# A change to a kernel

A Trainium2 kernel in raw Bass for eight cores. Each change is traced through the code before it is run; then its result is given, and at the end why.

## The inputs

From the reference program:

~~~python
kernel_name = 'mk_prb_d1_jaxref_2048_74f4a0'
def setup_inputs(seed: int = 0):
    np.random.seed(seed)
    _w = jnp.asarray
    def _L0_attn_setup():
        import jax, jax.numpy as jnp
        import numpy as np
        EPS = 1.1920929e-07
        def _rms(x):
            return x * jax.lax.rsqrt(jnp.mean(x * x, axis=-1, keepdims=True) + EPS)
        key = jax.random.key(seed)
        k0, k1, k2, k3 = jax.random.split(key, 4)
        B, S, D, DFF = (4, 2048, 2048, 8192)
        x = jax.random.normal(k0, (B, S, D), dtype=jnp.float32)
        w_qkv = jax.random.normal(k1, (3 * D, D), dtype=jnp.float32) * 0.02
        w_swiglu = jax.random.normal(k2, (2 * DFF, D), dtype=jnp.float32) * 0.02
        w_out = jax.random.normal(k3, (D, DFF), dtype=jnp.float32) * 0.02
        return {'x': x, 'w_qkv': w_qkv, 'w_swiglu': w_swiglu, 'w_out': w_out}
    _L0_attn_in = _L0_attn_setup()
    def _L0_ffn_setup():
        import jax, jax.numpy as jnp
        import numpy as np
        HIDDEN = 2048
        INTER = 8192
        SCALE = 64.0
        def fwht(x):
            orig_shape = x.shape
            n = orig_shape[-1]
            x = x.reshape(-1, n)
            h = 1
            while h < n:
                x = x.reshape(-1, n // (2 * h), 2, h)
                a, b = (x[:, :, 0, :], x[:, :, 1, :])
                x = jnp.stack([a + b, a - b], axis=2).reshape(-1, n)
                h *= 2
            return (x / jnp.sqrt(jnp.asarray(n, x.dtype))).reshape(orig_shape)
        key = jax.random.key(seed)
        ks = jax.random.split(key, 8)
        inp = jax.random.normal(ks[0], (4, 2048, HIDDEN), dtype=jnp.float32)
        SU_ug = jnp.where(jax.random.bernoulli(ks[1], 0.5, (HIDDEN,)), 1.0, -1.0).astype(jnp.float32)
        SU_dp = jnp.where(jax.random.bernoulli(ks[2], 0.5, (INTER,)), 1.0, -1.0).astype(jnp.float32)
        Wscale_ug = jax.random.uniform(ks[3], (2 * INTER,), jnp.float32, 0.5, 1.5)
        Wscale_dp = jax.random.uniform(ks[4], (HIDDEN,), jnp.float32, 0.5, 1.5)
        W_up = jax.random.normal(ks[5], (INTER, HIDDEN), dtype=jnp.float32) * 0.02
        W_gate = jax.random.normal(ks[6], (INTER, HIDDEN), dtype=jnp.float32) * 0.02
        W_down = jax.random.normal(ks[7], (HIDDEN, INTER), dtype=jnp.float32) * 0.02
        return {'input': inp, 'SU_ug': SU_ug, 'SU_dp': SU_dp, 'Wscale_ug': Wscale_ug, 'Wscale_dp': Wscale_dp, 'W_up': W_up, 'W_gate': W_gate, 'W_down': W_down}
    _L0_ffn_in = _L0_ffn_setup()
    _d = {
        "L0_attn_x": _L0_attn_in["x"],
        "L0_attn_w_qkv": _L0_attn_in["w_qkv"],
        "L0_attn_w_swiglu": _L0_attn_in["w_swiglu"],
        "L0_attn_w_out": _L0_attn_in["w_out"],
        "L0_ffn_SU_ug": _L0_ffn_in["SU_ug"],
        "L0_ffn_SU_dp": _L0_ffn_in["SU_dp"],
        "L0_ffn_Wscale_ug": _L0_ffn_in["Wscale_ug"],
        "L0_ffn_Wscale_dp": _L0_ffn_in["Wscale_dp"],
        "L0_ffn_W_up": _L0_ffn_in["W_up"],
        "L0_ffn_W_gate": _L0_ffn_in["W_gate"],
        "L0_ffn_W_down": _L0_ffn_in["W_down"],
    }
    _x0 = _d["L0_attn_x"]
    _d["L0_attn_x"] = jax.random.normal(jax.random.fold_in(jax.random.key(seed), 1), (2, 8192, 2048), dtype=_x0.dtype)
    del _x0
    return _d
~~~

## The kernel

This version passes the check below. Parts that the changes do not touch are left out, as marked.

~~~python
import numpy as np
import ml_dtypes
import concourse.bass as bass
import concourse.mybir as mybir
from contextlib import ExitStack
from concourse.bass_utils import run_bass_kernel_spmd
F32 = mybir.dt.float32
BF16 = mybir.dt.bfloat16
AF = mybir.ActivationFunctionType
ALU = mybir.AluOpType
D = 2048
T = 2048
NT = 4
TTK = 512
KCH = 16
NB = 48
NO = 16
# ... lines 18 to 27 left out
class Prog:
    def __init__(self, nc, es):
# ... lines 30 to 42 left out
        self.wdT = ap("wdT", [128, 128, 1024], F32, kind=inp)
# ... lines 44 to 52 left out
        self.xq_sp = ap("xq_sp", [NT, 128, KCH, TTK], BF16, kind=mid)
# ... lines 54 to 56 left out
        self.res_sp = ap("res_sp", [16, 128, T], F32, kind=mid)
        self.proj_sp = ap("proj_sp", [16, 128, T], F32, kind=mid)
        self.wdm_sp = ap("wdm_sp", [16, 128, 64 * 128], F32, kind=mid)
# ... lines 60 to 64 left out
        self.cmsk = sb("cmsk", [128, 4], F32)
# ... lines 66 to 73 left out
        self.bank = [es.enter_context(nc.psum_tensor(f"bank{i}", [128, TTK], F32)) for i in range(8)]
    def place(self, name, off, shape, dt):
        return self.nc.alloc_sbuf_tensor_at(name, shape, dt, offset=self.base + int(off))
    def at(self, name, kb, shape, dt):
        return self.place(name, (128 + kb) * KB, shape, dt)
    def sem(self, name):
        return self.es.enter_context(self.nc.semaphore(name))
    def sems(self, name, n):
        return [self.sem(f"{name}{i}") for i in range(n)]
    def w0(self, kc, c0, n):
        a = c0 // 512 * 8192 + kc * 512 + c0 % 512
        return self.big[:, a:a + n]
# ... lines 86 to 91 stand in the diff
        s = g.sem
        self.c_in = g.sems("f_c_in", 8)
        self.on_dv = s("f_on_dv")
        self.c_dv = s("f_c_dv")
        self.w_in = g.sems("f_w_in", 8)
        self.fm_in, self.tm_in = g.sems("f_fm_in", 5), g.sems("f_tm_in", 2)
# ... lines 98 to 103 stand in the diff
        self.os_dv, self.os_ac, self.ov_dv = s("o_os_dv"), s("o_os_ac"), s("o_ov_dv")
        self.odg_dv, self.ob_pe, self.ob_ac, self.os_st = s("o_dg_dv"), s("o_b_pe"), s("o_b_ac"), s("o_s_st")
        self.oxq_dv, self.oxq_st = s("o_xq_dv"), s("o_xq_st")
        self.rx_in, self.rx_dv, self.rx_st = g.sems("o_rx_in", 2), s("o_rx_dv"), g.sems("o_rx_st", 2)
        at = g.at
        self.xt = [at(f"f_xt{i}", 4 * i, [128, D], BF16) for i in range(2)]
        self.bco = at("f_bco", 8, [128, 512], F32)
        self.ot = [at(f"f_ot{i}", 10 + 2 * i, [128, TTK], F32) for i in range(2)]
        self.odg = at("f_odg", 10, [128, 640], F32)
        self.eye = at("f_eye", 14, [128, 128], F32)
        self.dg = at("f_dg", 14.5, [128, 128], F32)
        self.ones = at("f_ones", 15, [128, 128], F32)
        self.s0 = at("f_s0", 15.5, [128, 128], F32)
        self.acc_w = at("f_acc_w", 16, [128, D], F32)
        self.acc_kv = at("f_acc_kv", 24, [128, D], F32)
        self.xc = [at(f"f_xc{i}", 32 + 4 * i, [128, D], BF16) for i in range(5)]
        self.w = [at(f"f_w{i}", 52 + 4 * i, [128, D], BF16) for i in range(3)]
# ... lines 121 to 129 stand in the diff
        self.td = at("f_td", 74.5, [128, 16], F32)
# ... lines 131 to 152 stand in the diff
                q.wait_ge(self.st_dv, 4 * (b - 1))
            q.dma_start(out=self.xt[b % 2][:, :], in_=g.xf_tm[b]).then_inc(self.tm_in[b % 2], 16)
        def weight(i):
            half, c = divmod(i, 4)
            q.dma_start(out=g.big[:, 8192 * i:8192 * i + 8192], in_=g.wqkvT[1 + half, c]
                        ).then_inc(self.w_in[i], 16)
        tm(0)
        fm(0)
# ... lines 161 to 185 stand in the diff
    def sync(self, s):
        g = self.g
        def rx_load(o, i):
            n = 4 * o + i
            if n >= 2:
                s.wait_ge(self.rx_st[n % 2], 16 * (n // 2))
            s.dma_start(out=self.rx[n % 2][:, :], in_=g.xo_fm[o][:, 512 * i:512 * i + 512]
                        ).then_inc(self.rx_in[n % 2], 16)
        s.dma_start(out=self.eye[:, :], in_=g.eye[:, :]).then_inc(self.c_in[7], 16)
        s.dma_start(out=g.h128sb[:, :], in_=g.h128in[:, :]).then_inc(self.c_in[0], 16)
        s.dma_start(out=g.cmsk[:, :], in_=g.cmask[:, :]).then_inc(self.c_in[1], 16)
        s.dma_start(out=self.sudp[:, :], in_=g.su_dp2[:, :]).then_inc(self.c_in[2], 16)
        s.dma_start(out=g.suug[:, :], in_=g.su_ug2[:, :]).then_inc(self.c_in[3], 16)
# ... lines 199 to 275 stand in the diff
            s.wait_ge(self.st_dv, 4 * b + 3)
            s.activation(self.sm(b, 4), self.sm(b, 2), AF.Ln).then_inc(self.sm_ac, 1)
            s.wait_ge(self.sm_ac, 2 * b + 1)
            s.activation(self.sm(b, 5), self.sm(b, 4), AF.Exp, scale=-0.5).then_inc(self.sm_ac, 1)
        def own_scale(o):
            a = 5 * o
            s.wait_ge(self.os_dv, 4 * (o + 1))
            s.activation(self.os[:, 4:5], self.os[:, 2:3], AF.Ln).then_inc(self.os_ac, 1)
            s.activation(self.os[:, 5:6], self.os[:, 3:4], AF.Ln).then_inc(self.os_ac, 1)
            s.wait_ge(self.os_ac, a + 2)
# ... lines 286 to 310 stand in the diff
            s.activation(self.sm(b, 11), self.sm(b, 10), AF.Ln, scale=1.0 / D,
                         bias=self.sm(b, 3)).then_inc(self.sg_ac, 1)
# ... lines 313 to 327 stand in the diff
                    s.wait_ge(self.rx_dv, 8 * o)
                s.copy(self.bco[:, :], self.ps_b[:, :]).then_inc(self.ob_ac, 1)
# ... lines 330 to 332 left out
                s.copy(self.s0[:, :], self.ps_b[:, 0:128]).then_inc(self.ob_ac, 1)
    def vector(self, v):
        g = self.g
        def stats(b):
            v.wait_ge(self.tm_in[b % 2], 16 * (b // 2 + 1))
            for c in range(4):
                m = v.bn_stats(self.bn[:, 6 * c:6 * c + 6], self.xt[b % 2][:, 512 * c:512 * c + 512])
            m.then_inc(self.st_dv, 1)
            v.wait_ge(self.st_dv, 4 * b + 1)
            v.bn_aggr(self.sm(b, 0, 2), self.bn[:, 0:24]).then_inc(self.st_dv, 1)
            v.wait_ge(self.st_dv, 4 * b + 2)
            v.tensor_scalar(self.sm(b, 2), self.sm(b, 1), 1.0 + EPS_RMS, EPS_RMS * EPS_LN,
                            ALU.mult, ALU.add).then_inc(self.st_dv, 1)
            v.wait_ge(self.st_dv, 4 * b + 3)
            v.tensor_single_scalar(self.sm(b, 3), self.sm(b, 2), EPS_RMS, ALU.mult
                                   ).then_inc(self.st_dv, 1)
            if b >= 1:
                v.wait_ge(self.mb_pe, b)
            v.tensor_scalar_mul(self.dg[:, :], self.eye[:, :], self.sm(b, 0)).then_inc(self.dg_dv, 1)
        def centre(b):
# ... lines 353 to 359 stand in the diff
            for c in range(4):
                m = v.bn_stats(self.bn[:, 24 + 6 * c:30 + 6 * c], self.xo[:, 512 * c:512 * c + 512])
            m.then_inc(self.os_dv, 1)
            v.wait_ge(self.os_dv, 4 * o + 1)
            v.bn_aggr(self.os[:, 0:2], self.bn[:, 24:48]).then_inc(self.os_dv, 1)
            v.wait_ge(self.os_dv, 4 * o + 2)
            v.tensor_scalar(self.os[:, 2:3], self.os[:, 1:2], 1.0 + EPS_RMS, EPS_RMS * EPS_LN,
                            ALU.mult, ALU.add).then_inc(self.os_dv, 1)
            v.tensor_single_scalar(self.os[:, 3:4], self.os[:, 1:2], EPS_LN, ALU.add
                                   ).then_inc(self.os_dv, 1)
        def own_rows(o):
            v.wait_ge(self.os_ac, 5 * (o + 1))
            v.tensor_mul(self.os[:, 7:8], self.os[:, 0:1], self.os[:, 6:7]).then_inc(self.ov_dv, 1)
            v.tensor_single_scalar(self.os[:, 8:9], self.os[:, 11:12], 1.0, ALU.add
                                   ).then_inc(self.ov_dv, 1)
            v.tensor_mul(self.os[:, 9:10], self.os[:, 0:1], self.os[:, 11:12]).then_inc(self.ov_dv, 1)
# ... lines 376 to 378 left out
            for r in range(5):
                v.tensor_scalar_mul(self.odg[:, 128 * r:128 * r + 128], self.eye[:, :],
                                    self.os[:, 6 + r:7 + r]).then_inc(self.odg_dv, 1)
        def bcast(r):
            return self.bco[:, 128 * r:128 * r + 128].unsqueeze(1).to_broadcast([128, 4, 128])
        def own_xq(o):
            v.wait_ge(self.ofm_in, 16 * (o + 1))
            v.wait_ge(self.ob_ac, 2 * (o + 1))
            for i in range(4):
# ... lines 388 to 390 left out
                v.tensor_mul(t, x, bcast(0)).then_inc(self.oxq_dv, 1)
                v.wait_ge(self.oxq_dv, 2 * n + 1)
                v.tensor_sub(x, t, bcast(1)).then_inc(self.oxq_dv, 1)
        def own_res(o, i):
            n = 4 * o + i
            v.wait_ge(self.rx_in[n % 2], 16 * (n // 2 + 1))
            x = self.rx[n % 2][:, :].rearrange("p (k t) -> p k t", k=4)
            v.tensor_mul(x, x, bcast(2)).then_inc(self.rx_dv, 1)
            v.wait_ge(self.rx_dv, 2 * n + 1)
            v.tensor_sub(x, x, bcast(3)).then_inc(self.rx_dv, 1)
        def consts():
            v.memset(g.onesm[:, :], 1.0)
            v.memset(g.onesf[:, :], 1.0)
            v.memset(g.eps[:, 0:1], EPS_RMS)
            v.memset(g.eps[:, 1:2], 1e-6)
            v.wait_ge(self.c_in[4], 16)
            v.tensor_single_scalar(g.combu[:, :], self.tu[:, :], 64.0, ALU.mult).then_inc(self.c_dv, 1)
            v.wait_ge(self.c_in[2], 16)
            v.wait_ge(self.c_dv, 1)
            v.tensor_mul(g.combu[:, :], g.combu[:, :], self.sudp[:, :]).then_inc(self.c_dv, 1)
            v.wait_ge(self.c_in[5], 16)
            v.tensor_single_scalar(g.combg[:, :], self.tg[:, :], 64.0, ALU.mult).then_inc(self.c_dv, 1)
            v.wait_ge(self.c_in[6], 16)
# ... lines 414 to 423 stand in the diff
                                   ).then_inc(self.v_dv, 1)
            v.wait_ge(self.v_dv, n + 1)
            acc = self.acc_kv[:, 512 * c:512 * c + 512]
            if b == 0:
                v.tensor_copy(acc, self.wv[n % 2][:, :]).then_inc(self.a_dv, 1)
            else:
                v.tensor_add(acc, acc, self.wv[n % 2][:, :]).then_inc(self.a_dv, 1)
        def weights(b):
# ... lines 432 to 437 stand in the diff
        v.wait_ge(self.c_in[7], 16)
# ... lines 439 to 448 stand in the diff
                centre(b + 1)
            if first is not None:
# ... lines 451 to 465 stand in the diff
    return 32 * t + 16 + j
def gq(t, j):
# ... lines 468 to 470 left out
class Own:
    def __init__(self, g, f):
        self.g, self.f = g, f
        s = g.sem
        self.xq_in = g.sems("w_xq_in", 4)
        self.wq_in = g.sems("w_wq_in", 4)
        self.c_pe, self.cp_ac, self.sq_ac = s("w_c_pe"), s("w_cp_ac"), s("w_sq_ac")
# ... lines 478 to 481 left out
        self.r_st, self.r_in = g.sems("w_r_st", 2), s("w_r_in")
        self.z_dv, self.z_ac, self.y_dv, self.y_st = s("w_z_dv"), s("w_z_ac"), s("w_y_dv"), g.sems("w_y_st", 2)
        at = g.at
        self.slot = [at(f"w_slot{i}", 16 * i, [128, KCH * TTK], BF16) for i in range(2)]
        self.kb = at("w_kb", 32, [128, KCH * TTK], BF16)
# ... lines 487 to 498 left out
        self.ps_v = [g.bank[4], g.bank[5], g.bank[2]]
# ... lines 500 to 514 left out
    def sync(self, s):
        g, f = self.g, self.f
        def tile(t, dst, sem):
            s.dma_start(out=dst[:, :], in_=g.xq_sp[t].rearrange("p k t -> p (k t)")).then_inc(sem, 16)
# ... lines 519 to 522 left out
        s.wait_ge(f.oxq_st, 16 * NO)
        s.wait_ge(f.rx_st[0], 16 * 2 * NO)
        s.wait_ge(f.rx_st[1], 16 * 2 * NO)
        s.wait_ge(f.st_dv, 4 * NB)
        s.wait_ge(f.cen_dv, NB)
# ... lines 528 to 558 left out
    def tensor(self, pe):
        g, f = self.g, self.f
        def sums(n):
            j = n % KCH
            pe.wait_ge(self.sq_ac, n + 1)
# ... lines 564 to 567 left out
        def carries():
            pe.wait_ge(f.aw_dv, NB)
            pe.wait_ge(f.a_dv, 4 * NB)
# ... lines 571 to 574 left out
        def normed(n, w, x, bank):
            if n >= 3:
                pe.wait_ge(self.cp_ac, n - 2)
                pe.wait_ge(self.sq_ac, n - 2)
# ... lines 579 to 581 left out
        for t in range(NT):
            pe.wait_ge(self.xq_in[t % 2], 16 * (t // 2 + 1))
            for j in range(KCH):
                n = 16 * t + j
                if n == 0:
                    pe.wait_ge(f.e_ac, 4 * NB)
# ... lines 588 to 592 left out
            for j in range(KCH):
                n = 16 * t + j
                if n == 0:
                    pe.wait_ge(f.v_dv, 4 * NB)
# ... lines 597 to 624 left out
    def sigma(self, s, i):
# ... lines 626 to 628 left out
        s.activation(self.sig[:, :], self.ps_s[:, :], AF.Ln, scale=1.0 / D,
                     bias=self.g.eps[:, 0:1]).then_inc(self.sg_ac, 1)
# ... lines 631 to 635 left out
    def scalar(self, s):
# ... lines 637 to 643 left out
        def ratio(t, j):
            n = 16 * t + j
            s.wait_ge(self.sc_dv, 2 * (n + 1))
            s.copy(self.g.carry[:, j:j + 1], self.wc[n % 2][:, TTK - 1:TTK]).then_inc(self.rc_ac, 1)
            s.copy(self.g.carry[:, 16 + j:17 + j], self.kvc[n % 2][:, TTK - 1:TTK]).then_inc(self.rc_ac, 1)
            s.wait_ge(self.rc_ac, 4 * n + 1)
            s.activation(self.wc[n % 2][:, :], self.wc[n % 2][:, :], AF.Ln,
                         bias=self.g.eps[:, 1:2]).then_inc(self.rc_ac, 1)
# ... lines 652 to 654 left out
        def weight(t, j):
            n = 16 * t + j
            s.wait_ge(self.ks_dv, n + 1)
            s.activation(self.sl(self.kb, j), self.tmp[n % 2][:, :], AF.Exp).then_inc(self.x_ac, 1)
        for t in range(NT):
            for j in range(KCH):
# ... lines 661 to 663 left out
                else:
                    s.wait_ge(f.v_pe, 4 * NB)
# ... lines 666 to 714 left out
    def vector(self, v):
        g = self.g
        def scaled(t, j):
# ... lines 718 to 723 left out
            v.tensor_mul(self.tmp[n % 2][:, :], self.sl(self.kb, j), self.sig[:, :]).then_inc(self.ks_dv, 1)
        def value(t, j):
            n = 16 * t + j
            v.wait_ge(self.x_ac, n + 1)
            v.wait_ge(self.c_pe, gv(t, j) + 1)
            if n >= 8:
                v.wait_ge(self.sc_dv, 2 * (n - 7))
            v.tensor_mul(self.sl(self.wvr, n % 8), self.ps_v[n % 3][:, :], self.sl(self.kb, j)
                         ).then_inc(self.wv_dv, 1)
# ... lines 733 to 768 left out
        for t in range(1, NT):
            for j in range(8):
                self.query(v, t - 1, 2 * j)
                self.query(v, t - 1, 2 * j + 1)
                self.result(v, t - 1, 2 * j)
# ... lines 774 to 780 stand in the diff
def unit_done(n):
    m = n - WO
    if not 0 <= m < 3 * NPIECE or m % 3 == 0:
        return None
    return 2 * (m // 3) + m % 3 - 1
def xh_at(n, late):
    m = n - XO - late
    return m // 3 if m % 3 == 0 and 0 <= m < 3 * NXH else None
def slot_of(n):
    r, m = divmod(n, 192)
# ... lines 791 to 793 left out
class Ffn:
    def __init__(self, g, own):
# ... lines 796 to 798 left out
        self.w_in = g.sems("ff_w_in", RING)
        self.f_pe = s("ff_f_pe")
        self.sg_ac, self.mid_dv = s("ff_sg_ac"), s("ff_mid_dv")
# ... lines 802 to 815 stand in the diff
        self.ps_o = [g.bank[0], g.bank[1]]
        self.ps_h = [g.bank[3], g.bank[6]]
    def mid(self, k, t):
        return self.g.big[:, k * 1024 + t * TTK:k * 1024 + (t + 1) * TTK]
    def actt(self, k, t):
        return self.own.slot[1 - t][:, k * TTK:(k + 1) * TTK]
    @staticmethod
    def nmid(st, p, t):
        return 128 * (st // 2) + 2 * p + t
    @staticmethod
    def nout(st, oc, t):
        return 32 * (st // 2) + 2 * oc + t
    def gpsimd(self, q):
        g, own = self.g, self.own
        q.wait_ge(own.r_dv, 64)
        for n in range(NSLOT):
            st, h, i = slot_of(n)
            if n >= RING:
                q.wait_ge(self.f_pe, 2 * (n - RING + 1))
            if st in (0, 2):
                src = g.wswT[i]
            elif st in (4, 6):
                src = g.wugT[i]
            elif st in (1, 3):
# ... lines 840 to 846 stand in the diff
        g, own = self.g, self.own
        def act_load(src, h):
            for t in range(2):
                s.dma_start(out=own.slot[1 - t][:, :], in_=src[2 * h + t]).then_inc(self.act_in, 16)
        def base_load(m):
# ... lines 852 to 855 left out
            src = g.res_sp if st < 4 else g.proj_sp
            s.dma_start(out=self.ob[t][:, :], in_=src[oc][:, tt * TTK:(tt + 1) * TTK]).then_inc(self.b_in[t], 16)
        def store(m):
            st, oc, t = 2 * (m // 32) + 1, (m % 32) // 2, m % 2
            tt = 2 * (m // 32 % 2) + t
            s.wait_ge(self.ob_dv, m + 1)
# ... lines 862 to 871 stand in the diff
                s.wait_ge(self.xh_pe, 2 * x)
            s.dma_start(out=self.wb[0][:, :].rearrange("p (k t) -> p k t", k=KCH),
                        in_=g.xq_sp[tt][:, :, 64 * pc:64 * pc + 64]).then_inc(self.xh_in, 16)
            if x >= 2:
                s.wait_ge(self.xh_dv, 11 * (x - 2) + 3)
# ... lines 877 to 879 left out
        for n in range(NSLOT):
# ... lines 881 to 888 left out
            if x is not None and x + 1 < NXH:
                xh_load(x + 1)
            x = xh_at(n, 3)
            if x is not None:
                s.wait_ge(self.xh_dv, 11 * (x + 1))
# ... lines 894 to 902 stand in the diff
                    if st == 1:
                        act_load(g.y_sp, 1)
                    else:
                        s.wait_ge(self.xh_st, 16 * NXH)
# ... lines 907 to 909 left out
            if st % 2 == 1 and i % 4 == 3:
                oc = i // 4
                for t in range(2):
                    store(self.nout(st, oc, t))
# ... lines 914 to 938 stand in the diff
        g, own = self.g, self.own
        for n in range(NSLOT):
            st, h, i = slot_of(n)
            w = self.ring[n % RING]
            if i == 0 and st % 2 == 0 and st > 0:
                pe.wait_ge(self.act_in, 32 * (st // 2))
            pe.wait_ge(self.w_in[n % RING], 16 * (n // RING + 1))
            wk = lambda kc: w[:, kc * 128:(kc + 1) * 128]
# ... lines 947 to 973 left out
            if x is not None:
                pe.wait_ge(self.xh_dv, 11 * x + 1)
                if x == 0:
                    pe.wait_ge(own.sg_ac, 16)
                for c in range(2):
                    pe.matmul(self.ps_h[c][:, :], g.h128sb[:, :], self.wb[0][:, c * TTK:(c + 1) * TTK],
                              start=True, stop=True).then_inc(self.xh_pe, 1)
            u = unit_done(n - 1) if n >= 1 else None
            if u is not None and u >= NPIECE:
                k = u - NPIECE
                pe.wait_ge(self.wd_dv, 6 * (u + 1))
                if k >= 1:
                    pe.wait_ge(self.wd_ac, 2 * k)
                for c in range(2):
                    pe.matmul(self.ps_h[c][:, :], g.h128sb[:, :], self.wb[k % 2][:, c * TTK:(c + 1) * TTK],
# ... lines 989 to 994 stand in the diff
                own.sigma(s, 7)
            if st % 2 == 0 and i % 2 == 1:
                p = i // 2
                for t in range(2):
# ... lines 999 to 1004 left out
                    else:
                        s.activation(self.sg[t][:, :], self.ps_g[t][:, :], AF.Silu,
                                     scale=g.combg[:, p:p + 1]).then_inc(self.sg_ac, 1)
            if 1 <= n < 17:
                own.act_sigmoid(s, 48 + n - 1)
# ... lines 1010 to 1021 stand in the diff
            u, r = divmod(o, 6)
            s, d = divmod(r, 2)
            first = self.wx[2 * (u % 2)]
            other = self.wx[2 * (u % 2) + 1] if u < NPIECE else self.wx[1]
            src = other if s == 1 else first
            dst = first if s == 1 else other
            if s == 2 and u >= NPIECE:
                dst = self.wb[u % 2]
                if u < NPIECE + 2:
                    v.wait_ge(self.wm_st[1], 16 * 64)
                else:
                    v.wait_ge(self.wd_pe, 2 * (u - NPIECE - 1))
            if r == 0 and 2 <= u <= NPIECE + 1:
                v.wait_ge(self.wm_st[u % 2 if u < NPIECE else 0], 16 * (min(u, NPIECE) // 2))
            width = 128 * 2 ** s
            i3 = src[:, :].rearrange("p (b two w) -> p b two w", two=2, w=width)
# ... lines 1038 to 1043 stand in the diff
                v.wait_ge(self.wd_dv, o - d)
            if d == 0:
                v.tensor_add(o3[:, :, 0, :], i3[:, :, 0, :], i3[:, :, 1, :]).then_inc(self.wd_dv, 1)
            else:
                v.tensor_sub(o3[:, :, 1, :], i3[:, :, 0, :], i3[:, :, 1, :]).then_inc(self.wd_dv, 1)
        def xh_scale(x):
            v.wait_ge(self.xh_in, 32 * (x + 1))
            w = self.wb[0][:, :].rearrange("p (k t) -> p k t", k=KCH)
            v.tensor_mul(w, w, g.suug[:, :].unsqueeze(2).to_broadcast([128, KCH, 64])
                         ).then_inc(self.xh_dv, 1)
        def xh_leave(x, c):
            v.wait_ge(self.xh_pe, 2 * x + c + 1)
            s0 = self.s0[:, 64 * (x % 2):64 * (x % 2) + 64].unsqueeze(1).to_broadcast([128, 8, 64])
            v.tensor_mul(self.wx[0][:, c * TTK:(c + 1) * TTK].rearrange("p (k t) -> p k t", k=8),
                         self.ps_h[c][:, :].rearrange("p (k t) -> p k t", k=8), s0
                         ).then_inc(self.xh_dv, 1)
        def xh_stage(x, r):
            src = self.wx[r % 2]
            dst = self.wb[1] if r == 3 else self.wx[1 - r % 2]
            if r == 3 and x >= 1:
                v.wait_ge(self.xh_st, 16 * x)
            i3 = src[:, :].rearrange("p (b two w) -> p b two w", two=2, w=64 * 2 ** r)
            o3 = dst[:, :].rearrange("p (b two w) -> p b two w", two=2, w=64 * 2 ** r)
            v.wait_ge(self.xh_dv, 11 * x + 3 + 2 * r)
            v.tensor_add(o3[:, :, 0, :], i3[:, :, 0, :], i3[:, :, 1, :]).then_inc(self.xh_dv, 1)
            v.tensor_sub(o3[:, :, 1, :], i3[:, :, 0, :], i3[:, :, 1, :]).then_inc(self.xh_dv, 1)
# ... lines 1070 to 1153 left out
def _tile_w(wT):
    K, O = wT.shape
    kc, oc = K // 128, O // 128
    t = wT.reshape(kc, 128, oc, 128).transpose(2, 1, 0, 3)
    return np.ascontiguousarray(t)
def _prep_inputs(L0_attn_x, L0_attn_w_qkv, L0_attn_w_swiglu, L0_attn_w_out,
# ... lines 1160 to 1177 left out
    wdT = f(np.asarray(L0_ffn_W_down, np.float32).reshape(16, 128, 8, 8, 128)
# ... lines 1179 to 1197 left out
        m.update(xf_fm=xf_fm, xf_tm=xf_tm, xo_fm=f(xfm[b, NO * l:NO * l + NO]),
                 xo_tm=f(xtm[b, NO * l:NO * l + NO]), cmask=cm)
# ... lines 1200 to 1210 left out
~~~

## The check

Each version is built for the chip and then run in the instruction-level simulator with its race detector on. The run must end, and the outputs must be finite and agree with the reference within bounds. A version can fail by a data race, a semaphore race, a deadlock, NaN or inf, wrong values, a read of memory that it has not written, or a refusal by the build. The simulator fills memory that was never written with NaN and refuses most reads of bytes that still belong to an earlier tile.

## Change 1, to the kernel above

~~~diff
--- before.py
+++ after.py
@@ -86,6 +86,7 @@
     def w1(self, kc, c0, n):
         a = 32768 + c0 // 512 * 8192 + kc * 512 + c0 % 512
         return self.big[:, a:a + n]
+LEAD = 3
 class Foreign:
     def __init__(self, g):
         self.g = g
@@ -98,6 +99,7 @@
         self.st_dv, self.sm_ac = s("f_st_dv"), s("f_sm_ac")
         self.dg_dv, self.mb_pe = s("f_dg_dv"), s("f_mb_pe")
         self.cen_dv = s("f_cen_dv")
+        self.kr_ac = s("f_kr_ac")
         self.k_pe, self.sq_ac, self.sg_ac, self.e_ac = s("f_k_pe"), s("f_sq_ac"), s("f_sg_ac"), s("f_e_ac")
         self.v_pe, self.v_dv, self.a_dv, self.aw_dv = s("f_v_pe"), s("f_v_dv"), s("f_a_dv"), s("f_aw_dv")
         self.otm_in, self.ofm_in = s("o_tm_in"), s("o_fm_in")
@@ -121,9 +123,9 @@
         self.wv = [at(f"f_wv{i}", 64 + 2 * i, [128, TTK], F32) for i in range(2)]
         self.rx = [at(f"f_rx{i}", 68 + 2 * i, [128, TTK], F32) for i in range(2)]
         self.junk = at("f_junk", 72, [128, TTK], BF16)
-        self.smt = at("f_smt", 73, [128, 64], F32)
-        self.bn = at("f_bn", 73.25, [128, 48], F32)
-        self.os = at("f_os", 73.5, [128, 16], F32)
+        self.smt = at("f_smt", 73, [128, 128], F32)
+        self.bn = at("f_bn", 73.5, [128, 48], F32)
+        self.os = at("f_os", 73.75, [128, 16], F32)
         self.xo = at("f_xo", 74, [128, D], BF16)
         self.tu = at("f_tu", 74, [128, 64], F32)
         self.tg = at("f_tg", 74.25, [128, 64], F32)
@@ -131,22 +133,20 @@
         self.sudp = at("f_sudp", 74.75, [128, 64], F32)
         self.ps_k = g.bank[0:4]
         self.ps_v = g.bank[4:6]
-        self.ps_m = g.bank[6][:, 0:128]
-        self.ps_b = g.bank[7]
+        self.ps_m = [g.bank[6 + i][:, 0:128] for i in range(2)]
+        self.ps_b = g.bank[6]
     def sm(self, b, k, n=1):
-        c = 16 * (b % 4) + k
+        c = 16 * (b % 8) + k
         return self.smt[:, c:c + n]
     @staticmethod
-    def own_first(b):
-        return (b - 3) // 2 if b >= 3 and b % 2 == 1 and (b - 3) // 2 < NO else None
-    @staticmethod
-    def own_second(b):
-        return (b - 4) // 2 if b >= 4 and b % 2 == 0 and (b - 4) // 2 < NO else None
+    def own_at(b, step):
+        o, r = divmod(b - 5 - step, 2)
+        return o if r == 0 and 0 <= o < NO else None
     def gpsimd(self, q):
         g = self.g
         def fm(b):
             if b >= 5:
-                q.wait_ge(self.v_pe, 4 * (b - 4))
+                q.wait_ge(self.v_pe, 4 * max(b - 4, LEAD))
             q.dma_start(out=self.xc[b % 5][:, :], in_=g.xf_fm[b]).then_inc(self.fm_in[b % 5], 16)
         def tm(b):
             if b >= 2:
@@ -161,25 +161,34 @@
         weight(0)
         tm(1)
         fm(1)
-        for i in range(1, 4):
-            weight(i)
-        for i in range(4, 8):
-            weight(i)
-            if i == 4:
-                fm(2)
-                tm(2)
-        for b in range(NB):
+        tm(2)
+        fm(2)
+        weight(1)
+        weight(2)
+        weight(3)
+        tm(3)
+        fm(3)
+        weight(4)
+        weight(5)
+        tm(4)
+        fm(4)
+        weight(6)
+        weight(7)
+        for b in range(5, 7):
+            tm(b)
+            fm(b)
+        for b in range(LEAD + 1, NB):
             if b + 3 < NB:
                 fm(b + 3)
                 tm(b + 3)
-            o = self.own_first(b + 1)
+            o = self.own_at(b + 1, 0)
             if o is not None:
                 if o == 0:
                     q.wait_ge(self.c_dv, 4)
                 else:
                     q.wait_ge(self.oxq_st, 16 * o)
                 q.dma_start(out=self.xo[:, :], in_=g.xo_tm[o]).then_inc(self.otm_in, 16)
-            o = self.own_first(b)
+            o = self.own_at(b, 0)
             if o is not None:
                 q.wait_ge(self.os_dv, 4 * o + 1)
                 q.dma_start(out=self.xo[:, :], in_=g.xo_fm[o]).then_inc(self.ofm_in, 16)
@@ -199,77 +208,105 @@
         s.dma_start(out=self.tu[:, :], in_=g.wscu2[:, :]).then_inc(self.c_in[4], 16)
         s.dma_start(out=self.tg[:, :], in_=g.wscg2[:, :]).then_inc(self.c_in[5], 16)
         s.dma_start(out=self.td[:, :], in_=g.wscdp2[:, :]).then_inc(self.c_in[6], 16)
-        for b in range(NB):
-            o = self.own_first(b)
+        def rx_store(o, i):
+            n = 4 * o + i
+            s.wait_ge(self.rx_dv, 2 * (n + 1))
+            s.dma_start(out=g.res_sp[4 * i:4 * i + 4, :, 128 * o:128 * o + 128].rearrange(
+                "c p t -> p c t"),
+                in_=self.rx[n % 2][:, :].rearrange("p (c t) -> p c t", c=4)
+                ).then_inc(self.rx_st[n % 2], 16)
+        rx_load(0, 0)
+        rx_load(0, 1)
+        for b in range(LEAD + 1, NB):
+            o, x, r = (self.own_at(b, i) for i in range(3))
+            if x is not None:
+                s.wait_ge(self.oxq_dv, 8 * (x + 1))
+                s.dma_start(out=g.xq_sp[x // 4][:, :, 128 * (x % 4):128 * (x % 4) + 128],
+                            in_=self.xo[:, :].rearrange("p (k t) -> p k t", k=KCH)
+                            ).then_inc(self.oxq_st, 16)
+                for i in range(2):
+                    rx_store(x, i)
+                    rx_load(x, i + 2)
+            if r is not None:
+                for i in range(2, 4):
+                    rx_store(r, i)
+                    if r + 1 < NO:
+                        rx_load(r + 1, i - 2)
             if o is not None:
-                rx_load(o, 0)
-                rx_load(o, 1)
                 s.wait_ge(self.ob_ac, 2 * (o + 1))
                 s.dma_start(out=g.s0_sp[o], in_=self.s0[:, :]).then_inc(self.os_st, 16)
-            o = self.own_second(b)
-            if o is not None:
-                s.wait_ge(self.oxq_dv, 8 * (o + 1))
-                s.dma_start(out=g.xq_sp[o // 4][:, :, 128 * (o % 4):128 * (o % 4) + 128],
-                            in_=self.xo[:, :].rearrange("p (k t) -> p k t", k=KCH)
-                            ).then_inc(self.oxq_st, 16)
-                for i in range(4):
-                    n = 4 * o + i
-                    s.wait_ge(self.rx_dv, 2 * (n + 1))
-                    s.dma_start(out=g.res_sp[4 * i:4 * i + 4, :, 128 * o:128 * o + 128].rearrange(
-                        "c p t -> p c t"),
-                        in_=self.rx[n % 2][:, :].rearrange("p (c t) -> p c t", c=4)
-                        ).then_inc(self.rx_st[n % 2], 16)
-                    if i < 2:
-                        rx_load(o, i + 2)
     def tensor(self, pe):
         g = self.g
-        def keys(b):
-            pe.wait_ge(self.cen_dv, b + 1)
-            for c in range(4):
-                if b == 0:
-                    pe.wait_ge(self.w_in[c], 16)
-                else:
-                    pe.wait_ge(self.e_ac, 4 * (b - 1) + c + 1)
-                for kc in range(KCH):
-                    m = pe.matmul(self.ps_k[c][:, :], self.xc[b % 5][:, 128 * kc:128 * kc + 128],
-                                  g.w0(kc, 512 * c, 512), start=(kc == 0), stop=(kc == KCH - 1))
-                m.then_inc(self.k_pe, 1)
+        def keys(b, c, bank):
+            for kc in range(KCH):
+                m = pe.matmul(bank[:, :], self.xc[b % 5][:, 128 * kc:128 * kc + 128],
+                              g.w0(kc, 512 * c, 512), start=(kc == 0), stop=(kc == KCH - 1))
+            m.then_inc(self.k_pe, 1)
+        def values(b, c, n):
+            if n >= 2:
+                pe.wait_ge(self.v_dv, n - 1)
+            for kc in range(KCH):
+                m = pe.matmul(self.ps_v[n % 2][:, :], self.xc[b % 5][:, 128 * kc:128 * kc + 128],
+                              g.w1(kc, 512 * c, 512), start=(kc == 0), stop=(kc == KCH - 1))
+            m.then_inc(self.v_pe, 1)
         def spread(b):
             pe.wait_ge(self.dg_dv, b + 1)
-            if b >= 1:
-                pe.wait_ge(self.cen_dv, b)
-            pe.matmul(self.ps_m, self.ones[:, :], self.dg[:, :], start=True, stop=True
+            if b >= 2:
+                pe.wait_ge(self.cen_dv, b - 1)
+            o = self.own_at(b - 3, 0)
+            if o is not None:
+                pe.wait_ge(self.ob_ac, 2 * (o + 1))
+            pe.matmul(self.ps_m[b % 2], self.ones[:, :], self.dg[:, :], start=True, stop=True
                       ).then_inc(self.mb_pe, 1)
         def own_spread(o, i):
             pe.wait_ge(self.odg_dv, 5 * (o + 1))
+            pe.wait_ge(self.cen_dv, 2 * o + 7)
             if o or i:
                 pe.wait_ge(self.ob_ac, 2 * o + i)
             w = 128 if i else 512
             pe.matmul(self.ps_b[:, 0:w], self.ones[:, :], self.odg[:, 512 * i:512 * i + w],
                       start=True, stop=True).then_inc(self.ob_pe, 1)
-        def values(b, o):
-            for c in range(4):
-                n = 4 * b + c
-                if o is not None and c >= 2:
-                    own_spread(o, c - 2)
-                if b == 0:
-                    pe.wait_ge(self.w_in[4 + c], 16)
-                if n >= 2:
-                    pe.wait_ge(self.v_dv, n - 1)
-                for kc in range(KCH):
-                    m = pe.matmul(self.ps_v[n % 2][:, :], self.xc[b % 5][:, 128 * kc:128 * kc + 128],
-                                  g.w1(kc, 512 * c, 512), start=(kc == 0), stop=(kc == KCH - 1))
-                m.then_inc(self.v_pe, 1)
         pe.wait_ge(self.on_dv, 1)
         spread(0)
         spread(1)
-        for b in range(NB):
-            keys(b)
-            if b + 2 < NB:
-                spread(b + 2)
-            if b >= 1:
-                values(b - 1, self.own_first(b))
-        values(NB - 1, None)
+        for c in range(4):
+            pe.wait_ge(self.w_in[c], 16)
+            for b in range(LEAD):
+                n = LEAD * c + b
+                if c == 0:
+                    pe.wait_ge(self.cen_dv, b + 1)
+                if n >= 4:
+                    pe.wait_ge(self.kr_ac, n - 3)
+                keys(b, c, self.ps_k[n % 4])
+                if c == 0 and b == 0:
+                    spread(2)
+            if c == 2:
+                spread(3)
+        pe.wait_ge(self.cen_dv, LEAD + 1)
+        for c in range(4):
+            pe.wait_ge(self.w_in[4 + c], 16)
+            for b in range(LEAD):
+                values(b, c, LEAD * c + b)
+            if c == 0:
+                pe.wait_ge(self.kr_ac, 4 * LEAD)
+            keys(LEAD, c, self.ps_k[c])
+            if c == 2:
+                spread(4)
+        for b in range(LEAD + 1, NB + 1):
+            if b < NB:
+                pe.wait_ge(self.cen_dv, b + 1)
+                for c in range(4):
+                    pe.wait_ge(self.e_ac, 4 * (b - 1) + c + 1)
+                    keys(b, c, self.ps_k[c])
+                if b == LEAD + 1:
+                    spread(5)
+                if b + 2 < NB:
+                    spread(b + 2)
+            o = self.own_at(b, 0)
+            for c in range(4):
+                if o is not None and c >= 2:
+                    own_spread(o, c - 2)
+                values(b - 1, c, 4 * (b - 1) + c)
     def scalar(self, s):
         g = self.g
         def scale(b):
@@ -286,25 +323,13 @@
             s.activation(self.os[:, 6:7], self.os[:, 4:5], AF.Exp, scale=-0.5).then_inc(self.os_ac, 1)
             s.activation(self.os[:, 11:12], self.os[:, 5:6], AF.Exp, scale=-0.5).then_inc(self.os_ac, 1)
             s.activation(self.os[:, 12:13], self.os[:, 4:5], AF.Exp, scale=0.5).then_inc(self.os_ac, 1)
-        def square(b, c):
-            s.wait_ge(self.k_pe, 4 * b + c + 1)
-            if b or c:
-                s.wait_ge(self.sq_ac, 4 * b + c)
-            s.activation(self.junk[:, :], self.ps_k[c][:, :], AF.Square,
+        def square(b, c, n, bank):
+            s.wait_ge(self.k_pe, n + 1)
+            if n:
+                s.wait_ge(self.sq_ac, n)
+            s.activation(self.junk[:, :], bank[:, :], AF.Square,
                          accum_out=self.sm(b, 6 + c)).then_inc(self.sq_ac, 1)
-        scale(0)
-        scale(1)
-        for b in range(NB):
-            square(b, 0)
-            square(b, 1)
-            if b + 2 < NB:
-                scale(b + 2)
-            square(b, 2)
-            o = self.own_first(b)
-            if o is not None:
-                own_scale(o)
-            square(b, 3)
-            s.wait_ge(self.sq_ac, 4 * (b + 1))
+        def factor(b):
             s.activation(self.junk[:, 0:4], self.sm(b, 6, 4), AF.Copy,
                          accum_out=self.sm(b, 10)).then_inc(self.sg_ac, 1)
             s.wait_ge(self.sg_ac, 3 * b + 1)
@@ -313,15 +338,44 @@
             s.wait_ge(self.sg_ac, 3 * b + 2)
             s.activation(self.sm(b, 12), self.sm(b, 11), AF.Exp, scale=-0.5).then_inc(self.sg_ac, 1)
             s.wait_ge(self.sg_ac, 3 * b + 3)
-            if b == 0:
-                s.wait_ge(self.c_in[1], 16)
-            if b >= 3:
-                s.wait_ge(self.v_dv, 4 * (b - 2))
-                s.wait_ge(self.aw_dv, b - 2)
+        def weight(b, c, src):
+            s.activation(self.w[b % 3][:, 512 * c:512 * c + 512], src, AF.Exp,
+                         scale=self.sm(b, 12), bias=g.cmsk[:, b // 16:b // 16 + 1]).then_inc(self.e_ac, 1)
+        for b in range(LEAD):
+            scale(b)
+        for c in range(4):
+            for b in range(LEAD):
+                n = LEAD * c + b
+                square(b, c, n, self.ps_k[n % 4])
+                s.copy(self.w[b][:, 512 * c:512 * c + 512], self.ps_k[n % 4][:, :]).then_inc(self.kr_ac, 1)
+        s.wait_ge(self.c_in[1], 16)
+        s.wait_ge(self.sq_ac, 4 * LEAD)
+        s.wait_ge(self.kr_ac, 4 * LEAD)
+        for b in range(LEAD):
+            factor(b)
             for c in range(4):
-                s.activation(self.w[b % 3][:, 512 * c:512 * c + 512], self.ps_k[c][:, :], AF.Exp,
-                             scale=self.sm(b, 12), bias=g.cmsk[:, b // 16:b // 16 + 1]
-                             ).then_inc(self.e_ac, 1)
+                weight(b, c, self.w[b][:, 512 * c:512 * c + 512])
+        scale(LEAD)
+        for b in range(LEAD, NB):
+            square(b, 0, 4 * b, self.ps_k[0])
+            square(b, 1, 4 * b + 1, self.ps_k[1])
+            if b == LEAD:
+                scale(4)
+            elif b == LEAD + 1:
+                scale(5)
+            if b > LEAD and b + 2 < NB:
+                scale(b + 2)
+            square(b, 2, 4 * b + 2, self.ps_k[2])
+            o = self.own_at(b, 0)
+            if o is not None:
+                own_scale(o)
+            square(b, 3, 4 * b + 3, self.ps_k[3])
+            s.wait_ge(self.sq_ac, 4 * (b + 1))
+            factor(b)
+            s.wait_ge(self.v_dv, 4 * max(b - 2, LEAD))
+            s.wait_ge(self.aw_dv, b - 2)
+            for c in range(4):
+                weight(b, c, self.ps_k[c][:, :])
             if o is not None:
                 s.wait_ge(self.ob_pe, 2 * o + 1)
                 if o >= 1:
@@ -353,7 +407,7 @@
             v.wait_ge(self.mb_pe, b + 1)
             v.wait_ge(self.fm_in[b % 5], 16 * (b // 5 + 1))
             x = self.xc[b % 5][:, :].rearrange("p (k t) -> p k t", k=KCH)
-            v.tensor_sub(x, x, self.ps_m.unsqueeze(1).to_broadcast([128, KCH, 128])
+            v.tensor_sub(x, x, self.ps_m[b % 2].unsqueeze(1).to_broadcast([128, KCH, 128])
                          ).then_inc(self.cen_dv, 1)
         def own_stats(o):
             v.wait_ge(self.otm_in, 16 * (o + 1))
@@ -414,10 +468,8 @@
             v.tensor_single_scalar(g.combdp[:, :], self.td[:, :], 64.0, ALU.mult).then_inc(self.c_dv, 1)
             v.wait_ge(self.c_in[0], 16)
             v.wait_ge(self.c_in[3], 16)
-        def value(b, c):
-            n = 4 * b + c
+        def value(b, c, n):
             v.wait_ge(self.v_pe, n + 1)
-            v.wait_ge(self.e_ac, n + 1)
             v.wait_ge(self.sm_ac, 2 * (b + 1))
             v.scalar_tensor_tensor(self.wv[n % 2][:, :], self.ps_v[n % 2][:, :], self.sm(b, 5),
                                    self.w[b % 3][:, 512 * c:512 * c + 512], ALU.mult, ALU.mult
@@ -432,6 +484,7 @@
             if b == 0:
                 v.tensor_copy(self.acc_w[:, :], self.w[0][:, :]).then_inc(self.aw_dv, 1)
             else:
+                v.wait_ge(self.aw_dv, b)
                 v.tensor_add(self.acc_w[:, :], self.acc_w[:, :], self.w[b % 3][:, :]
                              ).then_inc(self.aw_dv, 1)
         v.memset(self.ones[:, :], 1.0).then_inc(self.on_dv, 1)
@@ -439,10 +492,28 @@
         stats(0)
         stats(1)
         centre(0)
-        for b in range(NB + 1):
+        stats(2)
+        centre(1)
+        centre(2)
+        consts()
+        stats(3)
+        centre(3)
+        v.wait_ge(self.e_ac, 4 * LEAD)
+        for b in range(LEAD):
+            weights(b)
+        for c in range(4):
+            for b in range(LEAD):
+                value(b, c, LEAD * c + b)
+            if c == 1:
+                stats(4)
+            if c == 2:
+                centre(4)
+        for b in range(LEAD + 1, NB + 1):
+            if b == LEAD + 1:
+                stats(5)
             if b + 2 < NB:
                 stats(b + 2)
-            first, second = self.own_first(b), self.own_second(b)
+            first, second, third = (self.own_at(b, i) for i in range(3))
             if first is not None:
                 own_stats(first)
             if b + 1 < NB:
@@ -451,15 +522,14 @@
                 own_rows(first)
             if second is not None:
                 own_xq(second)
-            if b == 0:
-                consts()
-            if b >= 1:
-                v.wait_ge(self.e_ac, 4 * b)
-                weights(b - 1)
-                for c in range(4):
-                    value(b - 1, c)
-                    if second is not None:
-                        own_res(second, c)
+            v.wait_ge(self.e_ac, 4 * b)
+            weights(b - 1)
+            for c in range(4):
+                value(b - 1, c, 4 * (b - 1) + c)
+                if second is not None and c % 2 == 1:
+                    own_res(second, c // 2)
+                if third is not None and c < 2:
+                    own_res(third, 2 + c)
 def gk(t, j):
     return 32 * t + j
 def gv(t, j):
@@ -774,7 +844,7 @@
                 self.result(v, t - 1, 2 * j + 1)
 NSLOT = 768
 NPIECE = 128
-RING = 5
+RING = 4
 NXH = 32
 XO = 18
 WO = XO + 3 * NXH + 3
@@ -802,14 +872,14 @@
         self.b_in, self.ob_dv, self.ob_st = g.sems("ff_b_in", 2), s("ff_ob_dv"), g.sems("ff_ob_st", 2)
         self.xh_in, self.xh_dv, self.xh_pe, self.xh_st = s("xh_in"), s("xh_dv"), s("xh_pe"), s("xh_st")
         self.wm_st, self.wd_in, self.wd_dv = g.sems("ff_wm_st", 2), g.sems("ff_wd_in", 2), s("ff_wd_dv")
-        self.wd_pe, self.wd_ac, self.wd_st = s("ff_wd_pe"), s("ff_wd_ac"), s("ff_wd_st")
+        self.wd_pe, self.wd_ac, self.wd_st = s("ff_wd_pe"), s("ff_wd_ac"), g.sems("ff_wd_st", 2)
         at = g.at
-        self.ring = [at(f"ff_ring{i}", kb, [128, 2048], BF16) for i, kb in enumerate((52, 56, 60, 64, 48))]
+        self.ring = [at(f"ff_ring{i}", kb, [128, 2048], BF16) for i, kb in enumerate((52, 56, 60, 64))]
         self.sg = [at(f"ff_sg{i}", 32 + 2 * i, [128, TTK], F32) for i in range(2)]
         self.ob = [at(f"ff_ob{i}", 36 + 2 * i, [128, TTK], F32) for i in range(2)]
         self.wx = [at(f"ff_wx{i}", kb, [128, 1024], F32) for i, kb in enumerate((40, 44, 68, 72))]
         self.wb = [at(f"ff_wb{i}", 72 + 2 * i, [128, 1024], BF16) for i in range(2)]
-        self.we = at("ff_we", 76, [128, 1024], BF16)
+        self.we = [at(f"ff_we{i}", kb, [128, 1024], BF16) for i, kb in enumerate((76, 48))]
         self.s0 = at("ff_s0", 76, [128, 128], F32)
         self.ps_u = [g.bank[4], g.bank[5]]
         self.ps_g = [g.bank[2], g.bank[7]]
@@ -840,7 +910,8 @@
                 src = g.woutT[i // 4][:, 16 * (i % 4):16 * (i % 4) + 16, :]
             else:
                 if st == 5 and i % 4 == 0:
-                    q.wait_ge(self.wd_st, 16 * 8 * (i // 4 + 1))
+                    for k in range(2):
+                        q.wait_ge(self.wd_st[k], 16 * 4 * (i // 4 + 1))
                 src = g.wdh_sp[i // 4][:, 2048 * (i % 4):2048 * (i % 4) + 2048]
             q.dma_start(out=self.ring[n % RING][:, :], in_=src).then_inc(self.w_in[n % RING], 16)
     def sync(self, s):
@@ -862,10 +933,6 @@
             dst = g.proj_sp[oc][:, tt * TTK:(tt + 1) * TTK] if st < 4 else g.out_fm[oc * 128:(oc + 1) * 128,
                                                            tt * TTK:(tt + 1) * TTK]
             s.dma_start(out=dst, in_=self.ob[t][:, :]).then_inc(self.ob_st[t], 16)
-        def unit_load(u):
-            src = g.wdT[u] if u < NPIECE else g.wdm_sp[(u - NPIECE) // 8][
-                :, 1024 * (u % 8):1024 * (u % 8) + 1024]
-            s.dma_start(out=self.wx[2 * (u % 2)][:, :], in_=src).then_inc(self.wd_in[u % 2], 16)
         def xh_load(x):
             tt, pc = divmod(x, 8)
             if x >= 1:
@@ -894,9 +961,6 @@
                 s.dma_start(out=g.xh_sp[x // 8][:, :, 64 * (x % 8):64 * (x % 8) + 64],
                             in_=self.wb[1][:, :].rearrange("p (k t) -> p k t", k=KCH)
                             ).then_inc(self.xh_st, 16)
-                if x == NXH - 1:
-                    unit_load(0)
-                    unit_load(1)
             if st % 2 == 1 and i == 0:
                 if st < 7:
                     s.wait_ge(self.f_pe, 2 * n)
@@ -914,25 +978,12 @@
                 if oc < 15:
                     for t in range(2):
                         base_load(self.nout(st, oc + 1, t))
-            u = unit_done(n)
-            if u is not None:
-                s.wait_ge(self.wd_dv, 6 * (u + 1))
-                if u >= NPIECE - 2 and u <= NPIECE:
-                    for i in range(2):
-                        s.wait_ge(self.wm_st[i], 16 * (63 if u < NPIECE else 64))
-                if u + 2 < 2 * NPIECE:
-                    unit_load(u + 2)
-                if u < NPIECE:
-                    s.dma_start(out=g.wdm_sp[u // 8].rearrange("p (a k o) -> p a k o", a=8, k=8)[
-                        :, :, u % 8, :],
-                        in_=self.wx[2 * (u % 2) + 1][:, :].rearrange("p (a o) -> p a o", a=8)
-                        ).then_inc(self.wm_st[u % 2], 16)
             u = unit_done(n - 2) if n >= 2 else None
             if u is not None and u >= NPIECE:
                 k = u - NPIECE
                 s.wait_ge(self.wd_ac, 2 * (k + 1))
                 s.dma_start(out=g.wdh_sp[k // 8][:, 1024 * (k % 8):1024 * (k % 8) + 1024],
-                            in_=self.we[:, :]).then_inc(self.wd_st, 16)
+                            in_=self.we[k % 2][:, :]).then_inc(self.wd_st[k % 2], 16)
         s.wait_ge(self.ob_st[0], 16 * 64)
         s.wait_ge(self.ob_st[1], 16 * 64)
     def tensor(self, pe):
@@ -989,6 +1040,10 @@
                               start=True, stop=True).then_inc(self.wd_pe, 1)
     def scalar(self, s):
         g, own = self.g, self.own
+        def unit_load(u):
+            src = g.wdT[u] if u < NPIECE else g.wdm_sp[(u - NPIECE) // 8][
+                :, 1024 * (u % 8):1024 * (u % 8) + 1024]
+            s.dma_start(out=self.wx[2 * (u % 2)][:, :], in_=src).then_inc(self.wd_in[u % 2], 16)
         for n in range(NSLOT):
             st, h, i = slot_of(n)
             if n == 0:
@@ -1010,12 +1065,29 @@
             u = unit_done(n - 1) if n >= 1 else None
             if u is not None and u >= NPIECE:
                 k = u - NPIECE
-                if k >= 1:
-                    s.wait_ge(self.wd_st, 16 * k)
+                if k >= 2:
+                    s.wait_ge(self.wd_st[k % 2], 16 * (k // 2))
                 for c in range(2):
                     s.wait_ge(self.wd_pe, 2 * k + c + 1)
-                    s.activation(self.we[:, c * TTK:(c + 1) * TTK], self.ps_h[c][:, :], AF.Copy,
+                    s.activation(self.we[k % 2][:, c * TTK:(c + 1) * TTK], self.ps_h[c][:, :], AF.Copy,
                                  scale=C2).then_inc(self.wd_ac, 1)
+            if n == WO - 2:
+                s.wait_ge(self.xh_dv, 11 * NXH)
+                unit_load(0)
+                unit_load(1)
+            u = unit_done(n)
+            if u is not None:
+                s.wait_ge(self.wd_dv, 6 * (u + 1))
+                if u >= NPIECE - 2 and u <= NPIECE:
+                    for i in range(2):
+                        s.wait_ge(self.wm_st[i], 16 * (63 if u < NPIECE else 64))
+                if u + 2 < 2 * NPIECE:
+                    unit_load(u + 2)
+                if u < NPIECE:
+                    s.dma_start(out=g.wdm_sp[u // 8].rearrange("p (a k o) -> p a k o", a=8, k=8)[
+                        :, :, u % 8, :],
+                        in_=self.wx[2 * (u % 2) + 1][:, :].rearrange("p (a o) -> p a o", a=8)
+                        ).then_inc(self.wm_st[u % 2], 16)
     def vector(self, v):
         g, own = self.g, self.own
         def transform(o):
@@ -1038,6 +1110,8 @@
             o3 = dst[:, :].rearrange("p (b two w) -> p b two w", two=2, w=width)
             if o == 0:
                 v.wait_ge(self.xh_dv, 11 * NXH)
+            if o == 6:
+                v.wait_ge(self.xh_st, 16 * NXH)
             if r == 0:
                 v.wait_ge(self.wd_in[u % 2], 16 * (u // 2 + 1))
             if o >= 1:
~~~

### Trace

1. Hunks in order.
 - `LEAD = 3`; new semaphore `f_kr_ac`.
 - `smt` grows to 128 columns with index `16 * (b % 8)`; `bn` and `os` shift.
 - `ps_m` becomes banks 6 and 7; `ps_b` moves from bank 7 to bank 6.
 - `own_at(b, step)` replaces the two helpers.
 - gpsimd: new prologue, new `fm` wait. sync: `rx` traffic spread over iterations.
 - tensor and scalar: blocks 0..2 run chunk-major, keys parked in `w[b]`.
 - vector: new prologue, `e_ac` wait lifted out of `value`, `own_res` split over two iterations.
 - Ffn: `RING` 4, `we` doubled (76 and 48 KB), `wd_st` doubled, unit DMAs moved from sync to scalar, wait on `xh_st` at `o == 6`.

2. Space. `smt` is 512 B, 73 to 73.5; `bn` 192 B ends at 73.6875; `os` 64 B at 73.75; `xo` starts at 74. No overlap. `we[1]` takes 48 to 50, the old `ring[4]` place.

3. Key prologue. n = 3c + b uses bank n % 4. Keys n waits `kr_ac >= n-3`, so copy n-4 is done. Is square n-4 done too? It stands before that copy on ScalarE, whose queue is strict FIFO by the Trainium skill's PSUM page; the code's `m.then_inc` after four `bn_stats` rests on the same completion order. `square` waits `k_pe n+1`: keys are emitted in the same n order. The first use of xc[1] and xc[2] waits `cen_dv` in c = 0. `keys(3, c)` follows `kr_ac 12`, so all four banks are free.

4. In-place Exp on `w[b]`: `kr_ac 12` and `sq_ac 12` precede it. `factor(b)` needs `sm(b,3)`; the chain stats, centre, `cen_dv`, keys, `k_pe` covers it. bf16 rounding of keys for 3 of 48 blocks costs under a percent of most weights, and `w` was bf16 already.

5. Rewriting `w`: `weight(3)` writes w[0] after `v_dv 12`, `aw_dv 1`; b = 4: 12 and 2; b = 6: `v_dv 16`, values(3), and 4. Right.

6. Vector prologue deadlock? centre(0) needs spread(0); stats(2) `mb_pe 2`; centre(2) needs spread(2), issued after `keys(0,0)`, which needs only `cen_dv 1` and weight(0). stats(3) makes dg 4; spread(3) at c = 2 feeds centre(3). Then `e_ac 12` depends on scalar, which depends on tensor's key phase only. stats(4) at c = 1 needs `mb_pe 4`; tensor's spread(4) at c = 2 needs dg 5 and feeds centre(4). Tensor values n needs `v_dv n-1`, at most n = 10 before spread(4), whose values vector consumes before centre(4). Closed, no cycle.

7. gpsimd prologue: tm(2) waits `st_dv 4`, tm(3) 8, tm(4) 12. The last needs stats(2), hence centre(0), independent of weights 4..7. tm(5) needs 16; stats(3) follows spread(2), needing weight(0) only. fm(5) waits `v_pe 12`, all lead values, so xc[0] is free; fm(6), fm(7) likewise; fm(8) waits 16, values(3). tm(6) waits 20: stats(4), which needs tm(4) alone.

8. `acc_kv`: value(1,c) now follows value(0,c) directly on the same slice. Is the read-after-write ordered? Between them stands `scalar_tensor_tensor` n+1 and `v.wait_ge(self.v_dv, n + 1)`; that later instruction on the FIFO completes after the preceding copy. `weights` got `v.wait_ge(self.aw_dv, b)`.

9. Removed `e_ac` in `value`: covered by `v.wait_ge(self.e_ac, 4 * b)` before values(b-1), and 12 in the prologue.

10. Steady entry, b = 4. Vector: stats(5), then stats(6) waits `mb_pe 6`; tensor issues spread(5) after keys(4), needing `cen_dv 5` and `e_ac 13..16`. Scalar's weight(3) needs `v_dv 12`, already met, and scale(4). scale(5) and scale(6) come in scalar's b = 4. spread(6) then needs dg 7, from stats(6). It moves.

11. Bank 6 sharing. own_spread(o) is in iteration 2o+5; spread(2o+6), bank 6, was issued in 2o+4 and is read by centre(2o+6). `pe.wait_ge(self.cen_dv, 2 * o + 7)` covers that. The next bank-6 spread is 2o+8: `own_at(b-3, 0)` gives divmod(2o, 2), so o, and waits `ob_ac 2(o+1)`. Odd spreads are on bank 7, guarded by `cen_dv b-1`. Could cen 2o+7 block? Vector does centre(b+1) before own_rows. Closed.

12. `own_res` split: o at 2o+6 does i = 0, 1; at 2o+7 i = 2, 3 after value c = 0, 1. Iteration 2o+7 is also first for o+1, and scalar overwrites `bco` only after `rx_dv 8(o+1)`. Deadlock? Tensor issues own_spread(o+1,0) after values c = 1; vector needs only values c = 0, 1 for those rows. own_spread(o+1,1) waits on scalar's `bco` copy, which waits on own_res i = 3. Progress holds.

13. sync: rx loads n = 0, 1 up front, n = 2, 3 in x, the next pair in r; each waits `rx_st[n%2] >= 16*(n//2)`. Order at b = 7 is r, then the s0 store for o = 1. Last r at b = 37 is under 48; 32 stores per parity, matching `16 * 2 * NO`. Waits around the s0 copy are left out.

14. Own's reuse: bank 7 is last read by centre(47), ordered by `cen_dv 48` on tensor.

15. `sm` reuse: stats(8) at iteration 6 rewrites slot 0, long consumed. With four slots stats(4) would have hit slot 0; eight removes that.

16. Ring 4: waits `2 * (n - RING + 1)` and `16 * (n // RING + 1)` follow the constant; 768 / 4 is whole.

17. `wd_st`: store k goes to [k%2]; scalar waits `16*(k//2)` for k >= 2, which is store k-2. Stage 5 asks 4 of each parity per 8 units. Both match; only one store per semaphore flies.

18. Unit DMAs on scalar. At n = 115 it waits `xh_dv 352`; sync's old point was n = 114, so vector reaches it without scalar's later slots. wx[0] readers are on vector, covered. wx[2] at 68 had earlier Own tenants whose lines are left out.
 - unit_done: 118 gives 0, 119 gives 1, 121 gives 2. The wait `wd_dv 6(u+1)` stands after scalar's slot work, and loads u+2 two slots ahead of use. The vector loop placing `transform` is left out; sync's old wait at the same slot suggests the ops lie at or before it.
 - For u >= 128, transform waits `wd_pe 2(u-129)`, matmuls of two units back, served by earlier slots of scalar. `wd_ac` for them precedes the blocking wait.

19. wx[3] (72..76) over wb[1], read by the last xh store: does anything order it? Transform 1's first write is o = 6, with `v.wait_ge(self.xh_st, 16 * NXH)`. The sync store at n = 114 does not depend on it. wm stores: transform u waits `wm_st[u%2]` for u-2; the reload at u = 126 waits 63 of each, which equals the stores issued by then.

20. The riskiest new accesses are bank 6 shared between spread and own_spread, closed by the `cen_dv` and `ob_ac` waits, and scalar blocking on `wd_dv`, whose peer loop is partly unseen. No fault follows from the printed lines; the forecast is a pass.

Verdict before the run: it passes the check (chance of passing: 80 in 100).

### Result

The version passed the check. It also gave the right result on a Trainium2 chip.

## Why change 1 passed

A near version failed with a data race:

~~~text
RaceCondition: Single-core race (core 0)
WRITE(ff_wx3_107) without proper synchronization with prior op READ(ff_wb1_109) that updates xh_st to 512, but this WRITE only waited on xh_st >= 496. The prior op is SDMA packets on HWDGE queue of SP (qSPDynamicHW) engines 0,1,2,3,4,5,6,7,8,9,10,11,12,13,14,15 (#371 on engine 0).
Prior Instruction I-852 :  SP DMACopy out=[dt.bfloat16@xh_sp_set+3146176:[[512, 2048], [1, 1], [1, 64]]] in=[dt.bfloat16@ff_wb1_109_set:[[1024, 128], [64, 16], [1, 64]]] queue=qSPDynamicHW mode=Copy oob_is_err=True cce_op=AluOpType.bypass single_packet=False ant_dge_precooked=False  update:S[xh_st]+=16
[cut]
~~~

From that version to this one:

~~~diff
--- before.py
+++ after.py
@@ -1111,4 +1111,6 @@
             if o == 0:
                 v.wait_ge(self.xh_dv, 11 * NXH)
+            if o == 6:
+                v.wait_ge(self.xh_st, 16 * NXH)
             if r == 0:
                 v.wait_ge(self.wd_in[u % 2], 16 * (u // 2 + 1))
~~~

It holds. The place where it could most easily have broken is the move of `unit_load` from `sync` to `scalar`. `ff_wx3` (72 to 76 KB) covers `wb[1]` (74 to 76 KB), which the last xh store reads at n = 114.

Unit 1 writes `wx[3]` first, at o = 6 (s = 0, `dst = other`). Vector's highest earlier wait on `xh_st` is `16 * x` for x = 31 in `xh_stage`, that is 496. The 32nd store makes it 512.

The near version lacks `if o == 6: v.wait_ge(self.xh_st, 16 * NXH)`. Its message names exactly this pair: WRITE of `ff_wx3`, READ of `ff_wb1` by I-852, 496 against 512.

In the kernel before the change, `sync` issued that store and then `unit_load(1)` on the same SP queue, and unit 1 waits for `wd_in[1]`. By the Trainium skill's DMA page, a later descriptor's completion on one queue of one SDMA engine implies that earlier reads there have finished, which is enough for this write after a read. A load from the Activation queue gives no such order. The deciding rule comes from the message and that page: where nothing else orders the two, a wait must reach the count of the DMA that it orders after. The near version was not run on a chip.

The trace in hindsight. The forecast was right. Step 19 decided it: it found the overlap, the first write at o = 6 and the closing line. Step 20 nevertheless named bank 6 and `wd_dv` as riskiest.

False steps:
- Step 6, "at most n = 10 before spread(4)": the bound is loose; the largest is n = 3·2+2 = 8, needing `v_dv` 7. The conclusion stands.
- Step 6, "depends on tensor's key phase only": scalar's `scale(b)` also waits for `st_dv`, and scalar waits for `c_in[1]` before the first in-place Exp. No cycle, since vector issues stats(0) to stats(2) before its `e_ac` 12 wait and `sync` loads `cmsk` at its start.
- Step 7, stats(4) "needs tm(4) alone": vector reaches it only after `e_ac` 12 and values n ≤ 5. No cycle, since `tm(6)` follows `weight(7)`.
- Step 18, "For u >= 128, transform waits `wd_pe`": u = 128 and 129 wait `wm_st[1]` at 1024; `wd_pe` starts at u = 130.

Steps 13 and 18 rested partly on left-out lines, and step 4's error size on a guess. The pass shows, for the simulator and that chip run, that those lines hold and that the outputs stay within bounds; it does not measure step 4's figure.

To carry over. When a DMA moves to another engine's queue, list the buffers overlapping those that earlier DMAs on the old queue read, and check that, where nothing else orders the two, the first later write waits for the last such DMA's full semaphore count.
